# A change to a kernel

A Trainium2 kernel in raw Bass. Each change is traced through the code before it is run; then its result is given, and at the end why.

## The inputs

From the reference program:

~~~python
kernel_name = 'mk_sandwich_d2_jaxref_r8_407d20'
~~~

The reference program's inputs, by name, type and shape:

~~~text
L0_attn_z: float32 [16, 512, 128]
L0_attn_ln_scale: float32 [128]
L0_attn_ln_bias: float32 [128]
L0_attn_w_qkv: float32 [128, 384]
L0_attn_w_proj: float32 [128, 128]
L0_attn_b_proj: float32 [128]
L0_ffn_kernel: bfloat16 [128, 128]
L0_ffn_input_scale: float32 [1]
L0_ffn_kernel_scale: float32 [1]
L0_ffn_bias: bfloat16 [128]
L1_attn_W_in: float32 [512, 128]
L1_attn_conv_w: float32 [256, 1, 4]
L1_attn_conv_b: float32 [256]
L1_attn_W_gates: float32 [512, 256]
L1_attn_b_gates: float32 [512]
L1_attn_forget_base: float32 [256]
L1_attn_W_out: float32 [128, 256]
L1_attn_gamma1: float32 [128]
L1_attn_gamma2: float32 [128]
L1_attn_W_grow: float32 [512, 128]
L1_attn_W_shrink: float32 [128, 256]
L1_ffn_w_gate: float32 [128, 8]
L1_ffn_w_expert: float32 [128, 128]
L1_ffn_b_expert: float32 [128]
~~~

## The kernel

This version passes the check below. Parts that the changes do not touch are left out, as marked.

~~~python
from contextlib import ExitStack
import concourse.bass as bass
from concourse import mybir
ALU = mybir.AluOpType
ACT = mybir.ActivationFunctionType
AX_X = mybir.AxisListType.X
F32 = mybir.dt.float32
BF16 = mybir.dt.bfloat16
U32 = mybir.dt.uint32
P = 128
D = 128
EPS = 1e-5
TWO_ONES = 1.0 + 0x3F80 / 2.0 ** 23
def wait(eng, sem, value):
    if isinstance(value, int):
        if value > 0:
            eng.wait_ge(sem, value)
    else:
        eng.wait_ge(sem, value)
# ... lines 20 to 33 left out
def raw_stats(nc, bn, src, raw, C):
    for c in range(C):
        nc.vector.bn_stats(bn[:, c, :], src(c)).then_inc(raw, 1)
def mean_var(nc, dve, bn, mv, raw, done, C, b, past_wait):
    wait_apart(dve, raw, C * (b + 1), past_wait)
    for c in range(C):
        nc.vector.bn_aggr(mv[:, c, :], bn[:, c, :]).then_inc(done, 1)
def norm_stats(nc, dve, src, bn, mv, raw, done, C, b, past_wait):
    raw_stats(nc, bn, src, raw, C)
    mean_var(nc, dve, bn, mv, raw, done, C, b, past_wait)
def attention_phase(nc, ctx, sems, psum, x_in, x_all, w, consts, NB):
    C = x_in.shape[1] // P
# ... lines 46 to 57 left out
    def sb(name, shape, dt=F32):
        return ctx.enter_context(nc.sbuf_tensor(name, shape, dt))
# ... lines 60 to 118 left out
    def live(i, off):
        return not isinstance(i, int) or 0 <= i + off < NB
# ... lines 121 to 333 left out
    def vector(dve, i, par, extra=None, steps=range(32)):
        def divide(u, b):
# ... lines 336 to 343 left out
            nc.vector.tensor_tensor(
                o_nat[:, :, u], o[:, :, 0:HD].rearrange("p (c g) d -> p c g d", c=C),
                rowsum_inv[:, :].rearrange("p (c g) -> p c g", c=C).unsqueeze(3).to_broadcast([P, C, 8, HD]),
                ALU.mult).then_inc(s["o_nat_ready"], 1)
        def split_max(half, b):
# ... lines 349 to 354 left out
            nc.vector.tensor_tensor(max_parts[:, :, :, 1], m, max_parts[:, :, :, 0], ALU.subtract)\
                .then_inc(s["max_split"], 1)
        def behind(u):
            q = s["quant_step"]
            b = i - 2
            if u == 0 and live(i, -2):
                wait(dve, q, 9 * b + 5)
                nc.vector.tensor_scalar(y_absmax[:, :], y_absmax[:, :], 464.0, 464.0, ALU.max, ALU.subtract)\
# ... lines 363 to 377 left out
            if u == 10 and live(i, -1):
# ... lines 379 to 381 left out
                nc.vector.tensor_tensor(att[:, :, :].rearrange("p c d -> p (c d)"), misc[:, :],
                                        z_res[:, :, :].rearrange("p c d -> p (c d)"), ALU.add)\
# ... lines 384 to 406 left out
            if u == 26 and live(i, -1):
                wait(dve, q, 9 * b + 2)
                nc.vector.tensor_tensor(y_sum[:, :], y_scaled[:, :], y_grid[:, :], ALU.add).then_inc(q, 1)
            if u == 27 and live(i, 1):
                split_max(0, i + 1)
            if u == 28 and live(i, -1):
                wait(dve, q, 9 * b + 3)
                wait(dve, s["yT_ps"], b)
                nc.vector.tensor_tensor(y_q[:, :, :].rearrange("p c d -> p (c d)"), y_sum[:, :], y_grid[:, :],
                                        ALU.subtract).then_inc(q, 1)
            if u == 30 and live(i, -1):
                nc.vector.tensor_reduce(y_absmax[:, :], y_scaled[:, :].rearrange("p (c d) -> p c d", c=C), AX_X,
# ... lines 419 to 425 left out
        for p in range(NP):
            j, b = (p + LEAD) % NP, (i if p < NP - LEAD else i + 1)
            for c in range(C):
                if C * p + c not in steps:
                    continue
                if live(b, 0):
# ... lines 432 to 434 left out
                    nc.vector.tensor_reduce(neg_max[j // 4][:, c, j % 4, :], score_ps[c % 2][:, :, :], AX_X, ALU.max,
# ... lines 436 to 443 left out
    def per_token(x):
        return x.unsqueeze(2).to_broadcast([P, C, D])
    PARTS = ("z_res", "zn", "x1", "f_b", "y", "split", "x2")
    def pool(gp, i, par, extra=None, parts=PARTS):
        TT, TS = nc.gpsimd.tensor_tensor, nc.gpsimd.tensor_scalar
# ... lines 449 to 453 left out
        def split(n, parts, rest):
            b = i + 2
            wait_apart(gp, s[n + "_hi"], 2 * (b + 1), past_wait)
            TT(rest[:, :], rest[:, :], parts[:, 0, :], ALU.subtract).then_inc(s[n + "_lo"], 1)
# ... lines 458 to 460 left out
            TT(parts[:, 2, :], rest[:, :], parts[:, 1, :], ALU.subtract).then_inc(s[n + "_lo"], 1)
        if "z_res" in parts and live(i, -1):
# ... lines 463 to 465 left out
            TT(z_res[:, :, :], x_of(b), per_token(mean_rs[:, b, 0, :]), ALU.subtract).then_inc(q, 1)
# ... lines 467 to 469 left out
            TT(z_res[:, :, :], z_res[:, :, :], consts["b_proj"][:, :].unsqueeze(1).to_broadcast([P, C, D]),
               ALU.add).then_inc(q, 1)
        if extra:
            extra()
        if "zn" in parts and live(i, 2):
# ... lines 475 to 477 left out
            TS(t(0), mv_a[:, :, 1], EPS, None, ALU.add).then_inc(q, 1)
# ... lines 479 to 486 left out
            TS(t(3), t(2), EPS, None, ALU.add).then_inc(q, 1)
# ... lines 488 to 492 left out
            TT(centred[:, :, :], x_of(b), per_token(mean_rs[:, b, 0, :]), ALU.subtract).then_inc(q, 1)
# ... lines 494 to 496 left out
        if "x1" in parts and live(i, -1):
# ... lines 498 to 500 left out
            TS(t(0), mv_b[:, :, 1], EPS, None, ALU.add).then_inc(q, 1)
# ... lines 502 to 506 left out
            for c in range(C):
                TS(att_c[:, c, :], att[:, c, :], tiny[:, 2, c:c + 1], tiny[:, 1, c:c + 1], ALU.add, ALU.mult)\
                    .then_inc(q, 1)
            wait_apart(gp, q, at0 + 7, past_wait)
            TT(x_of(b), x_of(b), att_c[:, :, :], ALU.add).then_inc(q, 1)
        if "f_b" in parts and live(i, -2):
# ... lines 513 to 515 left out
            TT(f_b[:, :, :], f_bf[:, :, :], consts["ffn_bias"][:, :].unsqueeze(1).to_broadcast([P, C, D]), ALU.add)\
                .then_inc(s["ffn_biased"], 1)
        if "y" in parts and live(i, -1):
# ... lines 519 to 521 left out
            TS(t(0), mv_c[:, :, 1], EPS, None, ALU.add).then_inc(q, 1)
            TT(att_c[:, :, :], x_of(b), per_token(mv_c[:, :, 0]), ALU.subtract).then_inc(q, 1)
# ... lines 524 to 535 left out
        if "x2" in parts and live(i, -2):
# ... lines 537 to 542 left out
            TT(f_c[:, :, :], f_b[:, :, :], per_token(tiny_bf[:, 0, :]), ALU.subtract).then_inc(q, 1)
            TS(tiny_bf[:, 2, :], tiny_bf[:, 1, :], EPS, None, ALU.add).then_inc(q, 1)
# ... lines 545 to 549 left out
            TT(t(7), t(6), poison[:, :], ALU.add).then_inc(q, 1)
# ... lines 551 to 553 left out
            TT(x_of(b), x_of(b), f_c[:, :, :], ALU.add).then_inc(q, 2)
# ... lines 555 to 585 left out
        if live(i, 0):
            max_rows_out(1, 0)
        if live(i, 1):
            stack_half("k", 1, i + 1, 1 - par)
        if live(i, 2):
            stack_half("q", 0, i + 2, par)
        if live(i, 1):
            max_rows_out(0, 1)
        if live(i, 2):
            stack_half("k", 0, i + 2, par)
    def iterate(eng, step, start=-2):
        for i in range(start, NB - 1):
            step(eng, i, i % 2)
    def last(eng, step, extra=None):
        step(eng, NB - 1, (NB - 1) % 2, extra)
    def tail(eng, step, i, **which):
        step(eng, i, i % 2, **which)
    return {"tensor": tensor, "scalar": scalar, "vector": vector, "pool": pool, "first_stats": first_stats, "load_x": load_x, "sync": sync, "tail": tail,
            "iterate": iterate, "last": last, "k_stacks": k_stack, "q_stacks": q_stack, "v_pad": v_pad, "probs": probs, "zn": zn, "q_parts": q_parts, "stack_dmas": STACK_DMAS}
def hawk_moe_phase(nc, ctx, sems, psum, x_all, slots, padded, acc_y, spare, ahead, w, consts, out, NB, T):
    C = T // P
    E = consts["rev"].shape[2]
    CAPACITY = 100
    TAPS = 4
    assert NB * C <= 256
    def sb(name, shape, dt=F32):
        return ctx.enter_context(nc.sbuf_tensor(name, shape, dt))
    two = lambda n: slots[:, n:n + 2, :]
    one = lambda n: slots[:, n, :]
    grown, h, gh = (two(n) for n in (0, 2, 4))
    xn2, t, h4, y, xn2T, h4T = (one(n) for n in range(6, 12))
    conv, gate_g = (two(12), two(14)), (two(16), two(18))
    tan_f, inp, alpha, beta = (two(n) for n in (20, 22, 24, 26))
    zx = (one(28), one(29))
    xn = one(30)
# ... lines 621 to 627 stand in the diff
    mv_x2 = ahead[:, 0:NB * C * 2].rearrange("p (b c s) -> p b c s", b=NB, c=C)
    rs_x2 = ahead[:, NB * C * 2:NB * C * 6].rearrange("p (n b c) -> p n b c", n=4, b=NB)
    rs = {n: sb(f"rs_{n}", [P, 3, C]) for n in ("h", "t", "x3", "y")}
    top = sb("top", [P, 8, C])
    exps = sb("exps", [P, C, E])
    shifted = sb("shifted", [P, C, E])
    ranked = sb("ranked", [P, C, E])
    placed = sb("placed", [P, C, E])
    chosen = sb("chosen", [P, C, E], BF16)
    counts = sb("counts", [P, E], BF16)
    counted = sb("counted", [P, E])
    pair0, pair1, bank_t, bank_o, bank_y, bank_r = psum
    log_ps = bank_r[:, 0:C * E]
    cum_ps = bank_r[:, 2 * C * E:3 * C * E]
    names = ("stat_x2_raw stat_x2 root_x rs_x2_step xn_step xn_ready xT_ps xT_ready xc_ps xc_copied conv_init conv_step gate_ps gate_ready "
             "forget_ps tanf_ready alpha_ready sq_ready om_ready beta_ready inp_ps inp_tanh u_ready xs_ready h_ready "
             "gh_ready z3_ready wout_ps xh_ready stat_h rs_h_step xn2_ready xn2T_ps xn2T_ready "
             "mg_ps mg_ready mx_ps grown_ready shrink_ps t_ready stat_t_raw stat_t rs_t_step tn_ready x3_ready "
             "stat_x3_raw stat_x3 rs_x3_step h4_ready h4T_ps h4T_ready y_ps y_ready stat_y_raw stat_y rs_y_step logits_ps "
             "taps_set top_step exps_ready route_step count_step cum_ready place_step yc_ready yn_ready yn_part x4_ready").split()
    s = {n: ctx.enter_context(nc.semaphore("l1_" + n)) for n in names}
    past_wait = sems["past_wait"]
    def live(i, off):
        return not isinstance(i, int) or 0 <= i + off < NB
    PAIR0 = [("forget", -1, s["tanf_ready"], 2, 2), ("xc", 0, s["conv_init"], 2, 2), ("gate", 0, s["gate_ready"], 1, 1)]
    PAIR1 = [("inp", -1, s["inp_tanh"], 2, 2), ("mg", -2, s["mg_ready"], 1, 1), ("mx", -2, s["grown_ready"], 1, 1)]
    BANK_T = [("xT", 0, s["xT_ready"], 1, 1), ("xn2T", -2, s["xn2T_ready"], 1, 1), ("h4T", -3, s["h4T_ready"], 1, 1)]
    BANK_Y = [("y", -4, s["y_ready"], 1, 1), ("shrink", -3, s["t_ready"], 1, 1)]
    def x2_stats(dve, b):
        wait(dve, sems["x2_step"], 10 * (b + 1))
        raw_stats(nc, bn_x2[b % 2], lambda c: x_all[:, b, c * D:(c + 1) * D], s["stat_x2_raw"], C)
        wait(dve, s["stat_x2_raw"], C * (b + 1))
        for c in range(C):
            nc.vector.bn_aggr(mv_x2[:, b, c, :], bn_x2[b % 2][:, c, :]).then_inc(s["stat_x2"], 1)
    def root_x(gp, b):
# ... lines 663 to 665 left out
    def roots_z(gp, b):
        TT, TS = nc.gpsimd.tensor_tensor, nc.gpsimd.tensor_scalar
        q, at = s["rs_x2_step"], 4 * b
        wait_apart(gp, s["stat_x2"], C * (b + 1), past_wait)
        TS(rs_x2[:, 0, b, :], mv_x2[:, b, :, 1], EPS, None, ALU.add).then_inc(q, 1)
# ... lines 671 to 675 left out
    def normed_x(gp, b):
        TT = nc.gpsimd.tensor_tensor
        per_token = lambda x: x.unsqueeze(2).to_broadcast([P, C, D])
# ... lines 679 to 681 left out
        TT(rows(xn), rows(x_all[:, b, :]), per_token(mv_x2[:, b, :, 0]), ALU.subtract).then_inc(s["xn_step"], 1)
# ... lines 683 to 687 left out
    def tensor(pe, i, par, between=None, drain=False):
# ... lines 689 to 712 left out
        def routed(i, free=None):
            if live(i, -4):
                b = i - 4
                wait(pe, s["h4T_ready"], b + 1)
                wait(pe, s["top_step"], 2 * b)
# ... lines 718 to 720 left out
                for c in range(C):
                    mm = nc.tensor.matmul(log_ps[:, c * E:(c + 1) * E], h4T[:, c * P:(c + 1) * P], w["route"][:, :],
                                          start=True, stop=True)
                mm.then_inc(s["logits_ps"], 1)
# ... lines 725 to 762 left out
        def gate_in(i):
            if live(i, -1):
                forget_or_inp("inp", pair1, PAIR1, 2, i - 1)
# ... lines 766 to 786 left out
        def cumulated(i):
            if live(i, -4):
                b = i - 4
                wait(pe, s["route_step"], 5 * b + 3)
                wait(pe, s["count_step"], 2 * b)
# ... lines 792 to 794 left out
                for c in range(C - 1):
                    later = bank_r[:, 2 * C * E + (c + 1) * E:3 * C * E]
                    nc.tensor.matmul(later, consts["ones"][:, :],
                                     chosen[:, c:c + 1, :].to_broadcast([P, C - 1 - c, E]),
                                     start=False, stop=False, skip_group_check=True)
                nc.tensor.matmul(cum_ps, consts["ones"][:, :], counts[:, :].unsqueeze(1).to_broadcast([P, C, E]),
                                 start=False, stop=True, skip_group_check=True).then_inc(s["cum_ready"], 1)
        def grow_gate(i, free=None):
            if live(i, -2):
                b = i - 2
                wait(pe, s["xn2T_ready"], b + 1)
                if free:
                    wait(pe, *free)
                else:
                    bank_free(pe, i, live, PAIR1, "mg")
                two_chunks(pair1, w["grow"], 0, [xn2T], s["mg_ps"])
        def gate(i, free=None):
            if live(i, 0):
                if free:
                    wait(pe, *free)
                else:
                    bank_free(pe, i, live, PAIR0, "gate")
                two_chunks(pair0, w["in"], 0, [xT], s["gate_ps"])
        def h4_t(i, free=None):
            if live(i, -3):
                b = i - 3
                wait(pe, s["h4_ready"], C * (b + 1))
                if free:
                    wait(pe, *free)
                else:
                    bank_free(pe, i, live, BANK_T, "h4T")
                transpose4(h4, s["h4T_ps"])
        def grow_mul(i, free=None):
            if live(i, -2):
                if free:
                    wait(pe, *free)
                else:
                    bank_free(pe, i, live, PAIR1, "mx")
                two_chunks(pair1, w["grow"], 2, [xn2T], s["mx_ps"])
# ... lines 834 to 841 stand in the diff
            wout(NB + 1)
            grow_gate(NB)
            grow_mul(NB)
            xn2_t(NB + 1, (s["xn2T_ready"], NB - 1))
            shrink(NB + 1, (s["t_ready"], NB - 2))
            grow_gate(NB + 1)
            h4_t(NB, (s["xn2T_ready"], NB))
            grow_mul(NB + 1)
            routed(NB + 1, (s["t_ready"], NB - 1))
            shrink(NB + 2, (s["y_ready"], NB - 2))
            cumulated(NB + 1)
            h4_t(NB + 1, (s["h4T_ready"], NB - 2))
            routed(NB + 2, (s["t_ready"], NB))
            h4_t(NB + 2)
            cumulated(NB + 2)
            routed(NB + 3, (s["y_ready"], NB - 1))
            cumulated(NB + 3)
        else:
            routed(i)
            forget(i)
            point(between, i, "forget")
            wout(i)
            shrink(i)
            x_t(i)
            gate_in(i)
            point(between, i, "inp")
            xn2_t(i)
            convolved(i)
            point(between, i, "conv")
            cumulated(i)
            grow_gate(i)
            gate(i)
            point(between, i, "gate")
            h4_t(i)
            grow_mul(i)
    def scalar(act, i, par, between=None, drain=False):
        A = nc.scalar.activation
        def route_exps(i):
            if live(i, -4):
                b = i - 4
                wait(act, s["top_step"], 2 * (b + 1))
                wait(act, s["route_step"], 5 * b)
                A(exps[:, :, :], shifted[:, :, :], ACT.Exp).then_inc(s["exps_ready"], 1)
        def decay(i):
            if live(i, -1):
                b = i - 1
                wait(act, s["forget_ps"], b + 1)
                wait(act, s["alpha_ready"], 2 * b)
                for n in range(2):
                    A(tan_f[:, n, :], pair0[:, n, :], ACT.Tanh, bias=consts["b_half"][:, n:n + 1], scale=0.5)\
                        .then_inc(s["tanf_ready"], 1)
                wait(act, s["h_ready"], 2 * b)
                wait(act, s["sq_ready"], b)
                for n in range(2):
                    wait(act, s["tanf_ready"], 2 * b + n + 1)
                    A(alpha[:, n, :], tan_f[:, n, :], ACT.Exp, bias=consts["k_half"][:, n:n + 1],
                      scale=consts["k_half"][:, n:n + 1]).then_inc(s["alpha_ready"], 1)
# ... lines 899 to 929 left out
        def gate_in(i):
            if live(i, -1):
                b = i - 1
                wait(act, s["inp_ps"], b + 1)
                for n in range(2):
                    A(inp[:, n, :], pair1[:, n, :], ACT.Tanh, bias=consts["b_half"][:, 2 + n:3 + n], scale=0.5)\
                        .then_inc(s["inp_tanh"], 1)
# ... lines 937 to 946 left out
                wait(act, s["conv_step"], (TAPS - 1) * i)
                A(xc_pad[:, TAPS - 1:], pair0[:, 1, :], ACT.Copy).then_inc(s["xc_copied"], 1)
                wait(act, s["inp_ps"], i - 1)
                wait(act, s["u_ready"], i - 1)
                A(conv[par][:, 1, :], pair0[:, 1, :], ACT.Identity, bias=consts["conv_b"][:, 1:2],
                  scale=consts["conv_w"][:, 1, TAPS - 1:TAPS]).then_inc(s["conv_init"], 1)
                A(conv[par][:, 0, :], pair0[:, 0, :], ACT.Identity, bias=consts["conv_b"][:, 0:1])\
                    .then_inc(s["conv_init"], 1)
        def grow_gelu(i):
            if live(i, -2):
                b = i - 2
                wait(act, s["mg_ps"], b + 1)
                wait(act, s["shrink_ps"], b)
                A(grown, pair1[:, :, :], ACT.Gelu).then_inc(s["mg_ready"], 1)
        def h4_t(i):
            if live(i, -3):
                b = i - 3
                wait(act, s["h4T_ps"], b + 1)
                wait(act, s["y_ps"], b)
                A(h4T, bank_t[:, :], ACT.Copy).then_inc(s["h4T_ready"], 1)
        def gate(i):
            par = i % 2
            if live(i, 0):
                wait(act, s["gate_ps"], i + 1)
                wait(act, s["gh_ready"], 2 * (i - 1))
                A(gate_g[par], pair0[:, :, :], ACT.Gelu).then_inc(s["gate_ready"], 1)
        def residual(i):
            par = i % 2
            if live(i, -1):
                b = i - 1
                wait(act, s["rs_x2_step"], 4 * (b + 1))
                wait(act, s["t_ready"], b - 1)
                wait(act, s["xn2_ready"], b - 1)
                for c in range(C):
                    A(zx[(par + 1) & 1][:, c * D:(c + 1) * D], x_all[:, b, c * D:(c + 1) * D], ACT.Identity,
# ... lines 982 to 989 stand in the diff
            root(NB)
            mean_square(NB)
            residual(NB)
            nc.scalar.preload_act_table_set("gelu_and_others")
            xn2_t(NB)
            grow_gelu(NB)
            mean_square(NB + 1)
            xn2_t(NB + 1)
            h4_t(NB)
            grow_gelu(NB + 1)
            route_exps(NB + 1)
            h4_t(NB + 1)
            route_exps(NB + 2)
            h4_t(NB + 2)
            route_exps(NB + 3)
        else:
            route_exps(i)
            decay(i)
            point(between, i, "alpha")
            mean_square(i)
            square(i)
            x_t(i)
            one_minus(i)
            root(i)
            point(between, i, "root")
            nc.scalar.preload_act_table_set("gelu_and_others")
            gate_in(i)
            point(between, i, "inp")
            xn2_t(i)
            convolved(i)
            point(between, i, "conv")
            grow_gelu(i)
            h4_t(i)
            gate(i)
            point(between, i, "gate")
            nc.scalar.preload_act_table_set("exp_and_others")
            residual(i)
    def vector(dve, i, par, between=None, drain=False):
        TT, TS, STT = nc.vector.tensor_tensor, nc.vector.tensor_scalar, nc.vector.scalar_tensor_tensor
        chunk = lambda x: (lambda c: x[:, c * D:(c + 1) * D])
        x_chunk = lambda b: (lambda c: x_all[:, b, c * D:(c + 1) * D])
        par1 = (par + 1) & 1
        def raw(which, name, src):
            raw_stats(nc, stats[which][0], src, s[f"stat_{name}_raw"], C)
        def aggregate(which, name, b):
            mean_var(nc, dve, *stats[which], s[f"stat_{name}_raw"], s[f"stat_{name}"], C, b, past_wait)
        def scaled(dst, src, mv, r, done):
            for c in range(C):
                TS(dst[:, c * D:(c + 1) * D], src(c), mv[:, c, 0:1], r[:, c:c + 1], ALU.subtract, ALU.mult)\
                    .then_inc(done, 1)
        def taps(which):
            q, at = s["conv_step"], (TAPS - 1) * i
            for tap in which:
                if tap == 0:
                    wait(dve, s["xc_copied"], i + 1)
                    wait(dve, s["conv_init"], 2 * i + 1)
                else:
# ... lines 1047 to 1078 stand in the diff
            if live(i, -4):
                b = i - 4
                q, at = s["route_step"], 5 * b
                wait(dve, s["top_step"], 2 * (b + 1))
                STT(ranked[:, :, :], shifted[:, :, :], 0.0, consts["rev"][:, :, :], ALU.is_ge, ALU.mult).then_inc(q, 1)
                wait(dve, q, at + 1)
                nc.vector.tensor_reduce(top[:, 1, :], ranked[:, :, :], AX_X, ALU.max).then_inc(q, 1)
                wait(dve, q, at + 2)
                wait(dve, s["cum_ready"], b)
                wait(dve, s["place_step"], 3 * b)
                TT(chosen[:, :, :], consts["rev"][:, :, :], top[:, 1, :].unsqueeze(2).to_broadcast([P, C, E]),
                   ALU.is_equal).then_inc(q, 1)
        def sum_h(i):
            par = i % 2
            if live(i, -2):
                b = i - 2
                wait(dve, s["wout_ps"], b + 1)
                wait(dve, s["z3_ready"], C * (b + 1))
                TT(zx[par], zx[par], bank_o[:, :], ALU.add).then_inc(s["xh_ready"], 1)
        def sum_t(i):
            par1 = (i + 1) % 2
            if live(i, -3):
                b = i - 3
                wait(dve, s["shrink_ps"], b + 1)
                wait(dve, s["x3_ready"], b)
                TT(t, zx[par1], bank_y[:, :], ALU.add).then_inc(s["t_ready"], 1)
                wait(dve, s["t_ready"], b + 1)
                raw("t", "t", chunk(t))
        def stats_t(i):
            if live(i, -3):
                aggregate("t", "t", i - 3)
        def stats_ahead(i):
            if i in (5, 6):
                x2_stats(dve, EARLY + i - 5)
        def exps_sum(i):
            if live(i, -4):
                b = i - 4
                q, at = s["route_step"], 5 * b
                wait(dve, s["exps_ready"], b + 1)
                nc.vector.tensor_reduce(top[:, 2, :], exps[:, :, :], AX_X, ALU.add).then_inc(q, 1)
        def exps_inv(i):
            if live(i, -4):
                b = i - 4
                q, at = s["route_step"], 5 * b
                wait(dve, q, at + 4)
                wait(dve, s["rs_y_step"], 5 * b)
                nc.vector.reciprocal(top[:, 3, :], top[:, 2, :]).then_inc(q, 1)
        def norm_t(i):
            if live(i, -3):
                b = i - 3
                wait(dve, s["rs_t_step"], 2 * (b + 1))
                scaled(t, chunk(t), stats["t"][1], rs["t"][:, 1, :], s["tn_ready"])
        def counts_of(i):
            if live(i, -4):
                b = i - 4
                qc, atc = s["count_step"], 2 * b
                wait(dve, qc, atc)
                nc.vector.tensor_reduce(counted[:, :], chosen[:, :, :].rearrange("p c e -> p e c"), AX_X, ALU.add)\
                    .then_inc(qc, 1)
        def raw_x3(i):
            if live(i, -3):
                b = i - 3
                wait(dve, s["x3_ready"], b + 1)
                raw("x3", "x3", x_chunk(b))
        def stats_x3(i):
            if live(i, -3):
                aggregate("x3", "x3", i - 3)
        def gated_in(i):
            par1 = (i + 1) % 2
            if live(i, -1):
                b = i - 1
                wait(dve, s["inp_tanh"], 2 * (b + 1))
                wait(dve, s["conv_init"], 2 * (b + 1))
                STT(inp, inp, 1.0, conv[par1], ALU.add, ALU.mult).then_inc(s["u_ready"], 1)
        def place(i):
            if live(i, -4):
                b = i - 4
                q, at = s["place_step"], 3 * b
                wait(dve, s["cum_ready"], b + 1)
                TT(placed[:, :, :], chosen[:, :, :], cum_ps.rearrange("p (c e) -> p c e", e=E), ALU.mult).then_inc(q, 1)
        def place_sum(i):
            if live(i, -4):
                b = i - 4
# ... lines 1162 to 1169 stand in the diff
        def first_tap(i):
            if live(i, 0):
                taps(range(0, 1))
        def norm_x3(i):
            if live(i, -3):
                b = i - 3
                wait(dve, s["rs_x3_step"], 2 * (b + 1))
                wait(dve, s["h4T_ps"], b)
                scaled(h4, x_chunk(b), stats["x3"][1], rs["x3"][:, 1, :], s["h4_ready"])
        def other_taps(i):
            if live(i, 0):
                taps(range(1, TAPS - 1))
        def scan(i):
            if live(i, -1):
                b = i - 1
                wait(dve, s["u_ready"], b + 1)
                wait(dve, s["beta_ready"], b + 1)
                STT(inp, inp, 0.5, beta, ALU.mult, ALU.mult).then_inc(s["xs_ready"], 1)
                wait(dve, s["xs_ready"], b + 1)
                wait(dve, s["gh_ready"], 2 * b)
                for n in range(2):
                    nc.vector.tensor_tensor_scan(h[:, n, :], alpha[:, n, :], inp[:, n, :], 0.0, ALU.mult, ALU.add)\
                        .then_inc(s["h_ready"], 1)
        def grow_mul(i):
            if live(i, -2):
                b = i - 2
                wait(dve, s["mx_ps"], b + 1)
                wait(dve, s["mg_ready"], b + 1)
                TT(grown, grown, pair1[:, :, :], ALU.mult).then_inc(s["grown_ready"], 1)
        if drain:
            routed(NB)
            ranks(NB)
            exps_sum(NB)
            exps_inv(NB)
            counts_of(NB)
            place(NB)
            place_sum(NB)
            gated_in(NB)
            sum_h(NB)
            scan(NB)
            sum_t(NB)
            stats_t(NB)
            norm_t(NB)
            sum_h(NB + 1)
            raw_x3(NB)
            stats_x3(NB)
            grow_mul(NB)
            norm_x3(NB)
            sum_t(NB + 1)
            stats_t(NB + 1)
            norm_t(NB + 1)
            raw_x3(NB + 1)
            stats_x3(NB + 1)
            grow_mul(NB + 1)
            routed(NB + 1)
            ranks(NB + 1)
            norm_x3(NB + 1)
            sum_t(NB + 2)
            stats_t(NB + 2)
            exps_sum(NB + 1)
            exps_inv(NB + 1)
            counts_of(NB + 1)
# ... lines 1232 to 1254 stand in the diff
        else:
            routed(i)
            ranks(i)
            sum_h(i)
            point(between, i, "xh")
            sum_t(i)
            stats_t(i)
            stats_ahead(i)
            exps_sum(i)
            exps_inv(i)
            norm_t(i)
            counts_of(i)
            raw_x3(i)
            stats_x3(i)
            gated_in(i)
            point(between, i, "u")
            place(i)
            place_sum(i)
            first_tap(i)
            norm_x3(i)
            other_taps(i)
            point(between, i, "taps")
            scan(i)
            grow_mul(i)
            point(between, i, "grown")
    def pool(gp, i, par, between=None, drain=False):
        TT, TS = nc.gpsimd.tensor_tensor, nc.gpsimd.tensor_scalar
        half_neg = consts["pow"][:, 0, :]
        per_token = lambda x: x.unsqueeze(2).to_broadcast([P, C, D])
        rows = lambda x: x.rearrange("p (c d) -> p c d", c=C)
        def rsqrt(name, b):
            q, mv, r = s[f"rs_{name}_step"], stats[name][1], rs[name]
            wait_apart(gp, s[f"stat_{name}"], C * (b + 1), past_wait)
            TS(r[:, 0, :], mv[:, :, 1], EPS, None, ALU.add).then_inc(q, 1)
            wait_apart(gp, q, 2 * b + 1, past_wait)
            TT(r[:, 1, :], r[:, 0, :], half_neg, ALU.pow).then_inc(q, 1)
        def x4(b):
            wait_apart(gp, s["yn_ready"], b + 1, past_wait)
            TT(x_all[:, b, :], x_all[:, b, :], acc_y, ALU.add).then_inc(s["x4_ready"], 1)
# ... lines 1294 to 1298 left out
                x4(i - 5)
        def norm_h(i):
            par = i % 2
            if live(i, -2):
                b = i - 2
                q, r = s["rs_h_step"], rs["h"]
                wait_apart(gp, s["stat_h"], C * (b + 1), past_wait)
                TS(r[:, 0, :], h_sum[:, :], 1.0 / D, None, ALU.mult).then_inc(q, 1)
                wait_apart(gp, q, 2 * b + 1, past_wait)
                TT(r[:, 2, :], r[:, 0, :], half_neg, ALU.pow).then_inc(q, 1)
                wait_apart(gp, q, 2 * b + 2, past_wait)
                wait_apart(gp, s["xn2T_ps"], b, past_wait)
                TT(rows(xn2), rows(zx[par]), per_token(r[:, 2, :]), ALU.mult).then_inc(s["xn2_ready"], 1)
        def root_t(i):
            if live(i, -3):
                rsqrt("t", i - 3)
        def root_ahead(i):
            if live(i, 1) and i > 2:
                root_x(gp, i + 1)
        def x3_sum(i):
            if live(i, -3):
                b = i - 3
                wait_apart(gp, s["tn_ready"], C * (b + 1), past_wait)
                TT(x_all[:, b, :], x_all[:, b, :], t, ALU.add).then_inc(s["x3_ready"], 1)
        def roots_ahead(i):
            if live(i, 0) and i > 1:
                roots_z(gp, i)
        def root_x3(i):
            if live(i, -3):
                rsqrt("x3", i - 3)
        def routed_root(i):
            if live(i, -4):
                b = i - 4
                q, at = s["rs_y_step"], 5 * b
                wait_apart(gp, s["route_step"], 5 * (b + 1), past_wait)
# ... lines 1334 to 1340 stand in the diff
                TT(rs["y"][:, 1, :], rs["y"][:, 0, :], half_neg, ALU.pow).then_inc(q, 1)
                if i > NB:
                    return
                wait_apart(gp, s["x4_ready"], b, past_wait)
                TT(rows(acc_y), rows(y), per_token(stats["y"][1][:, :, 0]), ALU.subtract).then_inc(s["yc_ready"], 1)
        def routed_sum(i):
            if live(i, -4):
                b = i - 4
                wait_apart(gp, s["place_step"], 3 * (b + 1), past_wait)
                wait_apart(gp, s["rs_y_step"], 5 * b + 4, past_wait)
                TT(rs["y"][:, 2, :], rs["y"][:, 1, :], top[:, 7, :], ALU.mult).then_inc(s["rs_y_step"], 1)
                if i > NB:
                    return
                wait_apart(gp, s["yc_ready"], b + 1, past_wait)
                wait_apart(gp, s["rs_y_step"], 5 * (b + 1), past_wait)
                TT(rows(acc_y), rows(acc_y), per_token(rs["y"][:, 2, :]), ALU.mult).then_inc(s["yn_ready"], 1)
                if i >= NB:
                    x4(b)
        def gate_mul(i):
            par = i % 2
            if live(i, -1):
                b = i - 1
                wait_apart(gp, s["h_ready"], 2 * (b + 1), past_wait)
                wait_apart(gp, s["gate_ready"], b + 1, past_wait)
                wait_apart(gp, s["wout_ps"], b, past_wait)
                for n in range(2):
                    TT(gh[:, n, :], h[:, n, :], gate_g[(par + 1) & 1][:, n, :], ALU.mult).then_inc(s["gh_ready"], 1)
        if drain:
            x4_late(NB)
            routed_root(NB)
            routed_sum(NB)
            norm_h(NB)
            gate_mul(NB)
            root_t(NB)
            x3_sum(NB)
            norm_h(NB + 1)
            root_x3(NB)
            root_t(NB + 1)
            x3_sum(NB + 1)
# ... lines 1380 to 1388 stand in the diff
            routed_sum(NB + 3)
        else:
            x_normed(i)
            x4_late(i)
            norm_h(i)
            point(between, i, "xn2")
            root_t(i)
            root_ahead(i)
            x3_sum(i)
            roots_ahead(i)
            root_x3(i)
            point(between, i, "x3")
            routed_root(i)
            routed_sum(i)
            gate_mul(i)
            point(between, i, "gh")
    def early_tensor(pe, u):
        if u == 14:
            wait(pe, s["xn_ready"], 1)
            wait(pe, sems["max_read"], 32 * NB)
            for c in range(C):
                mm = nc.tensor.transpose(pair1[:, 0, c * P:(c + 1) * P], xn[:, c * P:(c + 1) * P], consts["ident"][:, :])
            mm.then_inc(s["xT_ps"], 1)
        if u == 17:
            wait(pe, s["xT_ready"], 1)
            wait(pe, s["taps_set"], 1)
        if 17 <= u < 17 + TAPS:
            tap = u - 17
            nc.tensor.matmul(pair0[:, 0, :], w["in_tap"][:, tap, :], xT_pad[:, tap:tap + T],
                             start=(tap == 0), stop=(tap == TAPS - 1))
        if u == 17 + TAPS:
            nc.tensor.matmul(pair0[:, 1, :], w["in"][:, 0, 3 * P:4 * P], xT, start=True, stop=True)\
                .then_inc(s["xc_ps"], 1)
        if u in (27, 28):
            n = u - 27
# ... lines 1424 to 1445 left out
    def early_vector(dve, u):
# ... lines 1447 to 1450 left out
        if u == 13:
            nc.vector.tensor_tensor(w["in_tap"][:, :, :], w["in_tap"][:, :, :],
                                    w["in"][:, 0:1, 2 * P:3 * P].to_broadcast([P, 4, P]), ALU.mult)\
                .then_inc(s["taps_set"], 1)
        if u == 28:
            for tap in range(TAPS - 1):
# ... lines 1457 to 1461 left out
                nc.vector.scalar_tensor_tensor(conv[0][:, 1, :], xc_pad[:, tap:tap + T], consts["conv_w"][:, 1, tap:tap + 1],
                                               conv[0][:, 1, :], ALU.mult, ALU.add).then_inc(s["conv_step"], 1)
# ... lines 1464 to 1480 left out
    def store(sp, stored):
        with sp.Fori(0, NB) as b:
            wait_apart(sp, s["x4_ready"], b + 1, past_wait)
# ... lines 1484 to 1486 left out
    return {"tensor": tensor, "scalar": scalar, "vector": vector, "pool": pool, "store": store,
            "first_half": first_half, "all_free": all_free, "iterate": iterate, "early_tensor": early_tensor, "early_scalar": early_scalar, "early_vector": early_vector, "early_pool": early_pool, "ahead_pool": ahead_pool, "roots_z": roots_z,
            "counts": counts, "xc_pad": xc_pad, "xT_pad": xT_pad}
def build(nc, a, out):
    x_in = a["z"]
    NB, T = x_in.shape[0], x_in.shape[1]
    C = T // P
    E = a["w_gate"].shape[1]
    with ExitStack() as ctx:
        def sb(name, shape, dt=F32):
            return ctx.enter_context(nc.sbuf_tensor(name, shape, dt))
# ... lines 1498 to 1504 left out
        w.update({"in": sb("w_in", [P, 1, 4 * P]),  "gates": sb("w_gates", [P, 2, 4 * P]), "out": sb("w_out", [P, 2, P]),
                  "grow": sb("w_grow", [P, 1, 4 * P]), "shrink": sb("w_shrink", [P, 2, P]),
                  "route": sb("w_route", [P, E]), "expert": sb("w_expert", [P, P])})
# ... lines 1508 to 1512 left out
        consts.update({"tri": sb("tri", [P, P], BF16), "ones": sb("ones", [P, P], BF16), "rev": sb("rev", [P, C, E]),
# ... lines 1514 to 1537 left out
        loads += [(consts[n][:, :], a[n].rearrange("(a d) -> a d", a=1).to_broadcast([P, a[n].shape[0]]))
                  for n in ("b_proj", "ffn_bias", "s_in", "s_k")]
        loads1 = [(w["in"][:, 0, :], a["w_in"]), (w["gates"][:, :, :], a["w_gates"].rearrange("(k p) n -> p k n", p=P)),
# ... lines 1541 to 1545 left out
                  (w["in_tap"][:, :, :].rearrange("p k c -> p (k c)"),
                   a["conv_rows"].rearrange("(a d) -> a d", a=1).to_broadcast([P, 4 * P])),
                  (consts["b_expert"][:, :], a["b_expert"].rearrange("(a d) -> a d", a=1).to_broadcast([P, D]))]
        loads1 += [(consts[n][:, :], a[n].rearrange("(p a) -> p a", a=1)) for n in ("gamma1", "gamma2")]
        LOADED1, POOL_SET1 = 16 * len(loads1), 5 + E
# ... lines 1551 to 1553 left out
        def set_pads(eng, ops, which, done):
            stack, v = att["k_stacks"][which], att["v_pad"][which]
# ... lines 1556 to 1581 left out
        def _(gp):
# ... lines 1583 to 1602 left out
            nc.gpsimd.memset(layer1["counts"][:, :], 0.0).then_inc(pool_set1, 1)
            for e in range(E):
                nc.gpsimd.memset(consts["rev"][:, :, e:e + 1], float(E - e)).then_inc(pool_set1, 1)
# ... lines 1606 to 1620 left out
            def between(i, at):
# ... lines 1622 to 1627 left out
                if (i, at) == (3, "x3"):
                    att["tail"](gp, att["pool"], NB, parts=("x2",))
                    att["tail"](gp, att["pool"], NB + 1, parts=("f_b",))
                if (i, at) == (4, "x3"):
# ... lines 1632 to 1634 left out
        def _(dve):
# ... lines 1636 to 1650 left out
            TS(ffn_over, ffn_scaled, 464.0, 464.0, ALU.max, ALU.subtract).then_inc(dve_const, 1)
            TS(ffn_under, ffn_scaled, -464.0, 464.0, ALU.min, ALU.add).then_inc(dve_const, 1)
            dve.wait_ge(dve_const, 2)
            nc.vector.tensor_tensor(ffn_over, ffn_over, ffn_under, ALU.subtract)\
# ... lines 1655 to 1662 left out
            nc.vector.tensor_tensor(ffn_scaled, ffn_scaled, ffn_grid, ALU.add).then_inc(dve_set, 1)
            dve.wait_ge(dve_set, 8)
            nc.vector.tensor_tensor(ffn_scaled, ffn_scaled, ffn_grid, ALU.subtract)\
# ... lines 1666 to 1668 left out
            nc.vector.tensor_tensor(w["ffn"][:, :], ffn_scaled, ffn_over, ALU.add).then_inc(dve_set, 1)
# ... lines 1670 to 1672 left out
            def soft_terms():
# ... lines 1674 to 1681 left out
                TS(row(3), row(2), 2.0, None, ALU.add).then_inc(q, 1)
# ... lines 1683 to 1690 left out
                for n in range(TERMS - 2, 0, -1):
                    dve.wait_ge(q, 7 + TERMS - n)
                    nc.vector.scalar_tensor_tensor(row(5), row(5), 1.0 / (2 * n + 1), row(4), ALU.add, ALU.mult)\
                        .then_inc(q, 1)
                dve.wait_ge(q, 7 + TERMS)
                nc.vector.scalar_tensor_tensor(row(5), row(5), 1.0, row(3), ALU.add, ALU.mult).then_inc(q, 1)
                dve.wait_ge(q, SOFT)
                nc.vector.scalar_tensor_tensor(consts["k_half"][:, :], row(5), -8.0, row(6), ALU.mult, ALU.add)\
# ... lines 1699 to 1791 left out
def layouts(i):
    import numpy as np
    D = 128
    qkv = np.asarray(i["L0_attn_w_qkv"]).reshape(D, 8, 2, 8, 3)
    a = {"z": i["L0_attn_z"]}
    for n, which in (("w_q", 0), ("w_k", 1)):
        a[n] = qkv[..., which].reshape(D, 2, 4, 2, 8).transpose(0, 3, 1, 4, 2).reshape(D, D)
# ... lines 1799 to 1826 left out
~~~

## The check

Each version is built for the chip and then run in the instruction-level simulator with its race detector on. The run must end, and the outputs must be finite and agree with the reference within bounds. A version can fail by a data race, a semaphore race, a deadlock, NaN or inf, wrong values, a read of memory that it has not written, or a refusal by the build. The simulator fills memory that was never written with NaN and refuses most reads of bytes that still belong to an earlier tile.

## Change 1, to the kernel above

~~~diff
--- before.py
+++ after.py
@@ -621,7 +621,7 @@
     xT_pad = spare[:, 0:T + TAPS - 1]
     xT = xT_pad[:, TAPS - 1:]
     xc_pad = padded[:, 0:T + TAPS - 1]
-    stats = {n: (sb(f"bn_{n}", [P, C, 6]), sb(f"mv_{n}", [P, C, 2])) for n in ("t", "x3", "y")}
+    stats = {n: (sb(f"bn_{n}", [P, C, 6]), sb(f"mv_{n}", [P, C, 2])) for n in ("t", "x3", "y", "y_odd")}
     h_sum = sb("h_sum", [P, C])
     EARLY = NB - 2
     bn_x2 = [sb(f"bn_x2_{k}", [P, C, 6]) for k in range(2)]
@@ -834,8 +834,8 @@
         if drain:
             routed(NB)
             forget(NB)
+            gate_in(NB)
             cumulated(NB)
-            gate_in(NB)
             wout(NB)
             shrink(NB)
             xn2_t(NB)
@@ -982,8 +982,8 @@
                       bias=rs_x2[:, 3, b, c:c + 1], scale=rs_x2[:, 1, b, c:c + 1])\
                         .then_inc(s["z3_ready"], 1)
         if drain:
+            decay(NB)
             route_exps(NB)
-            decay(NB)
             square(NB)
             gate_in(NB)
             one_minus(NB)
@@ -1047,32 +1047,49 @@
                     wait(dve, q, at + tap)
                 STT(conv[par][:, 1, :], xc_pad[:, tap:tap + T], consts["conv_w"][:, 1, tap:tap + 1],
                     conv[par][:, 1, :], ALU.mult, ALU.add).then_inc(q, 1)
+        def y_of(i):
+            return (acc_y, "y_odd") if i == NB + 2 else (y, "y")
+        def largest(i):
+            b, q = i - 4, s["top_step"]
+            wait(dve, s["logits_ps"], b + 1)
+            nc.vector.tensor_reduce(top[:, 0, :], log_ps.rearrange("p (c e) -> p c e", e=E), AX_X, ALU.max)\
+                .then_inc(q, 1)
+        def below_largest(i):
+            b, q = i - 4, s["top_step"]
+            wait(dve, q, 2 * b + 1)
+            wait(dve, s["route_step"], 5 * b)
+            wait(dve, s["exps_ready"], b)
+            TT(shifted[:, :, :], log_ps.rearrange("p (c e) -> p c e", e=E),
+               top[:, 0, :].unsqueeze(2).to_broadcast([P, C, E]), ALU.subtract).then_inc(q, 1)
+        def stats_y(i):
+            if live(i, -4):
+                aggregate(y_of(i)[1], "y", i - 4)
         def routed(i):
             if live(i, -4):
                 b = i - 4
+                y, which = y_of(i)
                 wait(dve, s["y_ps"], b + 1)
+                if i > NB + 2:
+                    largest(i)
+                    below_largest(i)
                 if i > NB + 1:
-                    wait(dve, s["x4_ready"], b)
+                    wait(dve, s["x4_ready"], b - 1)
                 else:
                     wait(dve, s["yc_ready"], b)
                 TT(y.rearrange("p (c d) -> p c d", c=C), bank_y[:, :].rearrange("p (c d) -> p c d", c=C),
                    consts["b_expert"][:, :].unsqueeze(1).to_broadcast([P, C, D]), ALU.add).then_inc(s["y_ready"], 1)
-                q = s["top_step"]
-                wait(dve, s["logits_ps"], b + 1)
-                nc.vector.tensor_reduce(top[:, 0, :], log_ps.rearrange("p (c e) -> p c e", e=E), AX_X, ALU.max)\
-                    .then_inc(q, 1)
+                if i <= NB + 2:
+                    largest(i)
                 wait(dve, s["y_ready"], b + 1)
-                raw("y", "y", chunk(y))
-                wait(dve, q, 2 * b + 1)
-                wait(dve, s["route_step"], 5 * b)
-                wait(dve, s["exps_ready"], b)
-                TT(shifted[:, :, :], log_ps.rearrange("p (c e) -> p c e", e=E),
-                   top[:, 0, :].unsqueeze(2).to_broadcast([P, C, E]), ALU.subtract).then_inc(q, 1)
-                aggregate("y", "y", b)
+                raw(which, "y", chunk(y))
+                if i <= NB + 2:
+                    below_largest(i)
+                    stats_y(i)
         def routed_out(i):
             b = i - 4
+            y, which = y_of(i)
             wait(dve, s["rs_y_step"], 5 * (b + 1))
-            scaled(y, chunk(y), stats["y"][1], rs["y"][:, 2, :], s["yn_part"])
+            scaled(y, chunk(y), stats[which][1], rs["y"][:, 2, :], s["yn_part"])
             wait(dve, s["yn_part"], C * (i - NB))
             TT(x_all[:, b, :], x_all[:, b, :], y, ALU.add).then_inc(s["x4_ready"], 1)
         def ranks(i):
@@ -1162,8 +1179,9 @@
                 q, at = s["place_step"], 3 * b
                 wait(dve, q, at + 1)
                 nc.vector.tensor_reduce(top[:, 6, :], placed[:, :, :], AX_X, ALU.add).then_inc(q, 1)
-                wait(dve, s["count_step"], 2 * b + 1)
-                TT(counts[:, :], counts[:, :], counted[:, :], ALU.add).then_inc(s["count_step"], 1)
+                if b < NB - 1:
+                    wait(dve, s["count_step"], 2 * b + 1)
+                    TT(counts[:, :], counts[:, :], counted[:, :], ALU.add).then_inc(s["count_step"], 1)
                 wait(dve, q, at + 2)
                 wait(dve, s["rs_y_step"], 5 * b)
                 STT(top[:, 7, :], top[:, 6, :], float(CAPACITY), top[:, 3, :], ALU.is_le, ALU.mult).then_inc(q, 1)
@@ -1232,23 +1250,23 @@
             place(NB + 1)
             place_sum(NB + 1)
             norm_t(NB + 2)
-            routed_out(NB + 1)
             raw_x3(NB + 2)
             stats_x3(NB + 2)
             routed(NB + 2)
+            norm_x3(NB + 2)
             ranks(NB + 2)
+            routed_out(NB + 1)
             exps_sum(NB + 2)
             exps_inv(NB + 2)
-            norm_x3(NB + 2)
             counts_of(NB + 2)
             place(NB + 2)
             place_sum(NB + 2)
             routed_out(NB + 2)
             routed(NB + 3)
-            ranks(NB + 3)
             exps_sum(NB + 3)
             exps_inv(NB + 3)
-            counts_of(NB + 3)
+            stats_y(NB + 3)
+            ranks(NB + 3)
             place(NB + 3)
             place_sum(NB + 3)
             routed_out(NB + 3)
@@ -1334,7 +1352,8 @@
                 TT(top[:, 4, :], top[:, 3, :], top[:, 3, :], ALU.mult).then_inc(q, 1)
                 wait_apart(gp, q, at + 1, past_wait)
                 wait_apart(gp, s["stat_y"], C * (b + 1), past_wait)
-                TT(top[:, 5, :], top[:, 4, :], stats["y"][1][:, :, 1], ALU.mult).then_inc(q, 1)
+                var = stats["y_odd" if i == NB + 2 else "y"][1][:, :, 1]
+                TT(top[:, 5, :], top[:, 4, :], var, ALU.mult).then_inc(q, 1)
                 wait_apart(gp, q, at + 2, past_wait)
                 TS(rs["y"][:, 0, :], top[:, 5, :], EPS, None, ALU.add).then_inc(q, 1)
                 wait_apart(gp, q, at + 3, past_wait)
@@ -1380,9 +1399,9 @@
             root_x3(NB + 1)
             root_t(NB + 2)
             x3_sum(NB + 2)
+            root_x3(NB + 2)
             routed_root(NB + 1)
             routed_sum(NB + 1)
-            root_x3(NB + 2)
             routed_root(NB + 2)
             routed_sum(NB + 2)
             routed_root(NB + 3)
~~~

### Trace

1. The hunks, in order.
 - `stats` gains `"y_odd"`: two small SBUF tensors, `[P, C, 6]` and `[P, C, 2]`.
 - PE drain: `gate_in(NB)` moves ahead of `cumulated(NB)` (pair1, bank_r).
 - ACT drain: `decay(NB)` moves ahead of `route_exps(NB)`.
 - DVE `routed` is split into `largest`, `below_largest` and `stats_y`. Block NB-2 uses `acc_y` and `y_odd`, and the `x4_ready` wait drops from `b` to `b - 1`. `routed_out` follows `y_of`.
 - `place_sum` drops the `counts` update for b = NB-1.
 - DVE drain: `routed_out(NB+1)`, `norm_x3(NB+2)`, `ranks(NB+3)` and `stats_y(NB+3)` are placed anew, and `counts_of(NB+3)` goes.
 - Pool `routed_root` reads the variance from `y_odd` for i = NB+2.
 - Pool drain: `root_x3(NB+2)` moves ahead of `routed_root(NB+1)`.

2. `y_odd`: is it written before it is read? `raw(which, "y", chunk(y))` with which = "y_odd" fills `stats["y_odd"][0]`. `aggregate(y_of(i)[1], "y", i - 4)` waits `raw` for `C * (b + 1)` and then writes the mv half. Pool reads it after `wait_apart(gp, s["stat_y"], C * (b + 1), past_wait)`. `routed_out(NB+2)` reads it after `rs_y_step` reaches 5(NB-1). The growth is 8C fp32 per partition, which is small. The operands are SBUF fp32 as before.

3. PE: can `gate_in(NB)` ahead of `cumulated(NB)` block? `cumulated(NB)` has b = NB-4 and waits `route_step` 5b+3, given by `ranks(NB)` on DVE, which needs `routed(NB)` and counts from the previous block. `gate_in(NB)` is the inp matmul of block NB-1. Its pair1 predecessor is mx of an earlier iteration, whose evacuation is DVE `grow_mul(NB-1)`. DVE `gated_in(NB)` comes after `place(NB)`, which needs `cum_ready`, but `gate_in` does not need `gated_in(NB)`. The body of `forget_or_inp` is left out; on the printed lines no cycle appears.

4. ACT: `decay(NB)` waits `forget_ps` NB, `alpha_ready` 2(NB-1), `h_ready` 2(NB-1) and `sq_ready` NB-1. PE `forget(NB)` follows PE `routed(NB)`, which waits `top_step` 2b, a count from the previous block. `h_ready` 2(NB-1) comes from `scan(NB-1)`. None of these needs `route_exps(NB)`, so `exps_sum(NB)` on DVE only starts later.

5. `acc_y` at `routed(NB+2)`, b = NB-2: is the pool finished with it? The wait is `x4_ready` ≥ NB-3. Pool `x4` runs for blocks 0 to NB-4, the last one from `routed_sum(NB)` through `if i >= NB: x4(b)`, giving exactly NB-3. The next increment is DVE's own `routed_out(NB+1)`, now behind `routed(NB+2)` in program order, so it cannot meet this wait. For i > NB the pool returns before touching `acc_y`.

6. `y` at `routed(NB+3)`, b = NB-1: the wait is `x4_ready` ≥ NB-2, which is NB-3 plus the increment of `routed_out(NB+1)`, the last reader of `y`. `routed_out(NB+2)` reads `acc_y`, so it does not matter here. `store` waits `b + 1` per block, and the increments still come in block order.

7. `routed_out(NB+1)` now stands after `ranks(NB+2)`. It reads `rs["y"][:, 2, :]`, which pool `routed_sum(NB+2)` overwrites only after `place_step` 3(NB-1). That needs `place_sum(NB+2)`, behind `routed_out(NB+1)` and its `yn_part` wait on DVE. `mv_y` is not overwritten by block NB-2, which uses `y_odd`.

8. `norm_x3(NB+2)` waits `rs_x3_step` 2·NB from pool `root_x3(NB+2)`, now ahead of `routed_root(NB+1)`. That one waits `stat_x3` C·NB from DVE `stats_x3(NB+2)`, ahead of `routed(NB+2)`. DVE `norm_t(NB+2)` needs pool `root_t(NB+2)`, which is earlier still. `h4T_ps` NB-1 comes from PE `h4_t(NB+1)`. The order has no cycle.

9. The skipped `counts` update: `cumulated(NB+3)` waits `count_step` 2(NB-1), met by two increments for each of blocks 0 to NB-2. `counts_of(NB+3)` had no other printed reader once the sum is skipped. Whether an unseen line waits for a full `count_step` is not shown.

10. `largest` and `below_largest` early in `routed(NB+3)`: `logits_ps` NB, then `top_step` 2b+1, `route_step` 5b = 5(NB-1) and `exps_ready` NB-1. All are given by earlier blocks; `top_step` 2b+2 lets ACT run `route_exps(NB+3)`, whose own waits are `top_step` 2NB and `route_step` 5(NB-1). Both hold, so `exps_ready` reaches NB.

11. The new DVE tail is `routed(NB+3)`, `exps_sum`, `exps_inv`, `stats_y`, `ranks`, `place`. Do the `route_step` counts allow `exps_inv` ahead of `ranks`? The increments for a block are three in `ranks` (`ranked`, `top[:, 1]`, `chosen`), one in `exps_sum` and one in `exps_inv`. That is five, as pool's `5 * (b + 1)` confirms. On entry with b = NB-1 the count is 5(NB-1) = 5b.
 `exps_sum(NB+3)` waits only `exps_ready` b+1 and increments `route_step` to 5b+1.
 `exps_inv(NB+3)` then runs `wait(dve, q, at + 4)`, which is `route_step` ≥ 5b+4. The value is 5b+1. The three missing increments are in `ranks(NB+3)`, which stands later on this same DVE queue.

12. Could another engine supply them? Every printed increment of `route_step` is on DVE, in those three functions. ACT, PE and pool only wait on it: `route_exps` 5b, `cumulated` 5b+3, `routed_root` 5(b+1). The Trainium skill states that each engine has its own instruction stream and that VectorE's queue is strict FIFO, so `ranks` cannot pass the blocked reciprocal. The diff leaves `exps_inv` alone; its `at + 4` is printed unchanged. In the old order `ranks(NB+3)` preceded it and gave 5b+3, and `exps_sum` made 5b+4.

13. What follows: PE `cumulated(NB+3)` waits for 5b+3 and pool `routed_root(NB+3)` for 5b+5, and neither moves. `x4_ready` stops at NB-1, so the store of block NB-1 waits as well. The miscounted waits inside `ranks` (at+1 already met by `exps_sum`) would be a second fault, an unordered read of `ranked`, but `ranks` is never reached.

14. Weighing: the buffer changes, the earlier waits and the dropped counts close on their lines. The block in step 11 holds on every schedule, since only later instructions of the same queue could release it, and nothing found earlier fails first. The forecast is a deadlock at the reciprocal of `exps_inv(NB+3)`.

Verdict before the run: it deadlocks (chance of passing: 3 in 100).

### Result

The version deadlocked.

~~~text
DeadlockException: Deadlock detected!
simulate(): machine quiescent with 6 timeline(s) still parked — deadlock:
  Core 0: DVE waits for an instruction of its own.
  The program has branches, so an instruction said to be still to come may never run.
  Core 0: DVE is stuck at I-7694 (EventSemaphore, just before kernel.py:1142): l1_route_step (Sem220) is 76 and must be >= 79. DVE I-7695 (Reciprocal, kernel.py:1142) would add 1, but comes 1 instruction after this wait, on the same engine; 3 more instructions would add to it.
  Core 0: PL is stuck at I-3450 (TensorTensor, kernel.py:1352): l1_route_step (Sem220) is 76 and must be >= 80. DVE I-7695 (Reciprocal, kernel.py:1142) would add 1, but comes 1 instruction after I-7694, where DVE is stuck; 3 more instructions would add to it.
  Core 0: SP is stuck at I-1262 (EventSemaphore, just before kernel.py:1503): l1_x4_ready (Sem227) is 15 and must be >= 16. DVE I-7722 (TensorTensor, kernel.py:1094) would add 1, but comes 18 instructions after I-7694, where DVE is stuck.
  Core 0: PE is stuck at I-20941 (EventSemaphore, just before kernel.py:793): l1_route_step (Sem220) is 76 and must be >= 78. DVE I-7695 (Reciprocal, kernel.py:1142) would add 1, but comes 1 instruction after I-7694, where DVE is stuck; 3 more instructions would add to it.
  Core 0: ACT is stuck at I-20953 (EventSemaphore, just after kernel.py:884): barrier_Pool_Activation_PE_DVE_SP_release (Sem97) is 0 and must be >= 1. PL I-20962 (EventSemaphore) would add 4, but comes 10 instructions after I-3450, where PL is stuck.
~~~

## Trying a fix

Step 11 found this: `l1_route_step` is 76, 5·15 plus `exps_sum(NB + 3)`, and DVE's reciprocal wait needs 79. PE's 78, PL's 80 and SP's `l1_x4_ready` 16 follow. `ranks(NB + 3)` must return ahead of `exps_sum`, which also restores its own counts; `stats_y` may stay late.

~~~diff
--- before.py
+++ after.py
@@ -1264,8 +1264,8 @@
             routed_out(NB + 2)
             routed(NB + 3)
+            ranks(NB + 3)
             exps_sum(NB + 3)
             exps_inv(NB + 3)
             stats_y(NB + 3)
-            ranks(NB + 3)
             place(NB + 3)
             place_sum(NB + 3)
~~~

`ranks(NB + 3)` raises `route_step` from 75 to 78, which frees PE's `cumulated`; `exps_sum` gives the 79 that the reciprocal awaits, and the reciprocal gives the 80 for the pool. `stats_y` waits on nothing later. No count total or buffer changes. The remaining risk is a race in the tail that the deadlock hid, around `y` or the last `x4_ready` increment, or an omitted reader of `count_step`; the printed waits cover the visible ones. Chance of passing: 88 in 100.

The patched version passed the check.

The run confirms that restoring the order removes the deadlock and that no further fault shows in the simulator; the patched version was not run on a chip. The patch cures the fault. It gives up one part of the change, `ranks(NB + 3)` behind the exponent sum and `stats_y`, while `stats_y(NB + 3)` stays late. No run tested the other hunks alone, so none is proven by itself.

## Why change 1 failed

The deciding rule is the code's own count: `exps_inv` waits for an absolute value that includes the increments of `ranks`. The trace's use of the Trainium skill's statement that VectorE's queue is strict FIFO closes the case. Before the change the call order `ranks`, `exps_sum`, `exps_inv` protected these lines. A chip would hang too: the skill's page on hangs lists unsatisfiable semaphore waits as a usual cause.

The trace in hindsight. Steps 11 and 12 decided it, and both hold.

One sentence of step 10 is false: "All are given by earlier blocks" does not hold for `logits_ps` NB, which PE `routed(NB + 3)` gives for the same block, nor for `top_step` 2b+1, which `largest` gives just before. Both waits were met, since DVE went on to the wait before the reciprocal, so the verdict does not change.

The second fault of step 13 was never reached. The patched version lacks it, because `ranks` again increments first. Step 3 left the body of `forget_or_inp` open, step 9 left an unseen full-count wait on `count_step` open, and step 5 leans partly on the left-out head of the late `x4` call. The patched version keeps those edits, so the simulator found no fault in them; that settles nothing for a chip.

To carry over. When calls that share one counting semaphore are reordered on an engine, recount every absolute wait inside the moved calls and their neighbours against the increments that now precede it. A wait whose missing increments come later on the same in-order queue can never be met.
